# Start-up weight loads all issued from the sync queue, and tensor-engine warm-up matmuls before the attention and expert phases

A Trainium2 kernel in raw Bass, reviewed for correctness before it was run.

## The reference

~~~python
import numpy as np
import jax
import jax.numpy as jnp
def _softmax(x, axis=-1):
    return jax.nn.softmax(x, axis=axis)
def _gelu(x):
    return jax.nn.gelu(x, approximate=True)
def _silu(x):
    return jax.nn.silu(x)
def _sigmoid(x):
    return jax.nn.sigmoid(x)
def _layernorm(x, axis=-1, eps=1e-05):
    m = jnp.mean(x, axis=axis, keepdims=True)
    v = jnp.var(x, axis=axis, keepdims=True)
    return (x - m) / jnp.sqrt(v + eps)
def _scatter_add(tgt, idx, src, axis=0):
    return tgt.at[idx].add(src)
def _segment_sum(src, seg, n):
    return jax.ops.segment_sum(src, seg, n)
kernel_name = 'mk_decoder_preln_d1_seqx_r8_860fb2'
def setup_inputs(seed: int=0):
    np.random.seed(seed)
    _w = jnp.asarray
    def _rec_inputs():
        import jax
        import jax.numpy as jnp
        _rk = jax.random.key(seed)
        x = -0.000125 + 0.9999 * jax.random.normal(jax.random.fold_in(_rk, 1), (32, 64, 256), jnp.float32)
        _lenS = 64 - jax.random.randint(jax.random.fold_in(_rk, 7), (32,), 0, max(1, 64 // 4) + 1, jnp.int32)
        _lenS2 = 64 - jax.random.randint(jax.random.fold_in(_rk, 8), (32,), 0, max(1, 64 // 4) + 1, jnp.int32)
        _ctx_2048P = jax.random.normal(jax.random.fold_in(_rk, 11), (32, 16, 256), jnp.float32)
        _ctx_2048c = jax.random.dirichlet(jax.random.fold_in(_rk, 511), 0.3 * jnp.ones((16,), jnp.float32), (32, 64))
        _ctx_2048t = jnp.einsum('bsk,bkd->bsd', _ctx_2048c, _ctx_2048P)
        _ctx_2048t = _ctx_2048t * jax.lax.rsqrt(jnp.mean(jnp.square(_ctx_2048t)) + 1e-12) * 0.953939
        ctx_2048 = -0.000514642 + 1.00011 * (_ctx_2048t + 0.3 * jax.random.normal(jax.random.fold_in(_rk, 611), (32, 64, 256), jnp.float32))
        _validS = jnp.arange(64)[None, :] < _lenS[:, None]
        _validS2 = jnp.arange(64)[None, :] < _lenS2[:, None]
        _causal = jnp.tril(jnp.ones((64, 64), dtype=bool))
        mask_BxS2_bk0 = jnp.logical_not(jnp.broadcast_to(_validS2[:, :], (32, 64)))
        return (x, ctx_2048, mask_BxS2_bk0)
    x, ctx_2048, mask_BxS2_bk0 = _rec_inputs()
    def _L0_attn_setup():
        import jax, jax.numpy as jnp
        import numpy as np
        NUM_HEADS = 16
        key = jax.random.key(seed)
        k1, k2, k3 = jax.random.split(key, 3)
        B, S, H = (2, 256, 256)
        x = jax.random.normal(k1, (B, S, H), dtype=jnp.float32)
        lim_qkv = (6.0 / (H + 3 * H)) ** 0.5
        lim_out = (6.0 / (H + H)) ** 0.5
        Wqkv = jax.random.uniform(k2, (3 * H, H), jnp.float32, -lim_qkv, lim_qkv)
        bqkv = jnp.zeros((3 * H,), jnp.float32)
        Wout = jax.random.uniform(k3, (H, H), jnp.float32, -lim_out, lim_out)
        bout = jnp.zeros((H,), jnp.float32)
        return {'x': x, 'Wqkv': Wqkv, 'bqkv': bqkv, 'Wout': Wout, 'bout': bout}
    _L0_attn_all = _L0_attn_setup()
    _L0_attn_in = {k: v for k, v in _L0_attn_all.items() if k in ('Wqkv', 'bqkv', 'Wout', 'bout')}
    del _L0_attn_all
    def _L0_xattn_setup():
        import jax, jax.numpy as jnp
        import numpy as np
        H = 256
        NH = 16
        HD = H // NH
        EPS = 1e-06
        def rmsnorm(x, w, eps=EPS):
            var = jnp.mean(x * x, axis=-1, keepdims=True)
            return x * jax.lax.rsqrt(var + eps) * w
        key = jax.random.key(seed)
        ks = jax.random.split(key, 9)
        B, L, M = (4, 512, 32)
        s = 1.0 / np.sqrt(H)
        return {'hidden_states': jax.random.normal(ks[0], (B, L, H), dtype=jnp.float32), 'memory_tokens': jax.random.normal(ks[1], (B, M, H), dtype=jnp.float32), 'memory_mask': jax.random.randint(ks[2], (B, M), 0, 2).astype(bool), 'norm_w': jnp.ones((H,), dtype=jnp.float32), 'wq': jax.random.normal(ks[3], (H, H), dtype=jnp.float32) * s, 'wk': jax.random.normal(ks[4], (H, H), dtype=jnp.float32) * s, 'wv': jax.random.normal(ks[5], (H, H), dtype=jnp.float32) * s, 'wo': jax.random.normal(ks[6], (H, H), dtype=jnp.float32) * s, 'wg': jax.random.normal(ks[7], (H, H), dtype=jnp.float32) * s}
    _L0_xattn_all = _L0_xattn_setup()
    _L0_xattn_in = {k: v for k, v in _L0_xattn_all.items() if k in ('norm_w', 'wq', 'wk', 'wv', 'wo', 'wg')}
    del _L0_xattn_all
    def _L0_ffn_setup():
        import jax, jax.numpy as jnp
        import numpy as np
        D_MODEL = 256
        D_FF = 176
        N_EXPERTS = 6
        TOP_K = 2
        B, S = (8, 512)
        key = jax.random.key(seed)
        ks = jax.random.split(key, 6)
        x = jax.random.normal(ks[0], (B, S, D_MODEL), dtype=jnp.float32)
        W1 = jax.random.normal(ks[1], (N_EXPERTS, D_MODEL, D_FF), dtype=jnp.float32) * 0.02
        b1 = jax.random.normal(ks[2], (N_EXPERTS, D_FF), dtype=jnp.float32) * 0.02
        W2 = jax.random.normal(ks[3], (N_EXPERTS, D_FF, D_MODEL), dtype=jnp.float32) * 0.02
        b2 = jax.random.normal(ks[4], (N_EXPERTS, D_MODEL), dtype=jnp.float32) * 0.02
        gate_W = jax.random.normal(ks[5], (N_EXPERTS, D_MODEL), dtype=jnp.float32) * 0.02
        return {'x': x, 'gate_W': gate_W, 'W1': W1, 'b1': b1, 'W2': W2, 'b2': b2}
    _L0_ffn_all = _L0_ffn_setup()
    _L0_ffn_in = {k: v for k, v in _L0_ffn_all.items() if k in ('gate_W', 'W1', 'b1', 'W2', 'b2')}
    del _L0_ffn_all
    return {'x': x, 'ctx_2048': ctx_2048, 'mask_BxS2_bk0': mask_BxS2_bk0, 'L0_attn_Wqkv': _L0_attn_in['Wqkv'], 'L0_attn_bqkv': _L0_attn_in['bqkv'], 'L0_attn_Wout': _L0_attn_in['Wout'], 'L0_attn_bout': _L0_attn_in['bout'], 'L0_xattn_norm_w': _L0_xattn_in['norm_w'], 'L0_xattn_wq': _L0_xattn_in['wq'], 'L0_xattn_wk': _L0_xattn_in['wk'], 'L0_xattn_wv': _L0_xattn_in['wv'], 'L0_xattn_wo': _L0_xattn_in['wo'], 'L0_xattn_wg': _L0_xattn_in['wg'], 'L0_ffn_gate_W': _L0_ffn_in['gate_W'], 'L0_ffn_W1': _L0_ffn_in['W1'], 'L0_ffn_b1': _L0_ffn_in['b1'], 'L0_ffn_W2': _L0_ffn_in['W2'], 'L0_ffn_b2': _L0_ffn_in['b2']}
def reference(x, ctx_2048, mask_BxS2_bk0, L0_attn_Wqkv, L0_attn_bqkv, L0_attn_Wout, L0_attn_bout, L0_xattn_norm_w, L0_xattn_wq, L0_xattn_wk, L0_xattn_wv, L0_xattn_wo, L0_xattn_wg, L0_ffn_gate_W, L0_ffn_W1, L0_ffn_b1, L0_ffn_W2, L0_ffn_b2):
    import jax
    import jax.numpy as jnp
    def _L0_attn_ref(x, Wqkv, bqkv, Wout, bout):
        import jax, jax.numpy as jnp
        import numpy as np
        NUM_HEADS = 16
        B, S, H = x.shape
        nh = NUM_HEADS
        hd = H // nh
        qkv = jnp.einsum('bsh,oh->bso', x, Wqkv) + bqkv
        q, k, v = jnp.split(qkv, 3, axis=-1)
        q = q.reshape(B, S, nh, hd).transpose(0, 2, 1, 3)
        k = k.reshape(B, S, nh, hd).transpose(0, 2, 1, 3)
        v = v.reshape(B, S, nh, hd).transpose(0, 2, 1, 3)
        scale = hd ** (-0.5)
        scores = jnp.einsum('bhqd,bhkd->bhqk', q, k) * scale
        causal = jnp.triu(jnp.ones((S, S), dtype=bool), k=1)
        scores = jnp.where(causal, -jnp.inf, scores)
        attn = jax.nn.softmax(scores, axis=-1)
        out = jnp.einsum('bhqk,bhkd->bhqd', attn, v)
        out = out.transpose(0, 2, 1, 3).reshape(B, S, H)
        return jnp.einsum('bsh,oh->bso', out, Wout) + bout
    def _L0_xattn_ref(hidden_states, memory_tokens, memory_mask, norm_w, wq, wk, wv, wo, wg):
        import jax, jax.numpy as jnp
        import numpy as np
        H = 256
        NH = 16
        HD = H // NH
        EPS = 1e-06
        def rmsnorm(x, w, eps=EPS):
            var = jnp.mean(x * x, axis=-1, keepdims=True)
            return x * jax.lax.rsqrt(var + eps) * w
        B, L, C = hidden_states.shape
        M = memory_tokens.shape[1]
        scale = HD ** (-0.5)
        x = rmsnorm(hidden_states, norm_w)
        q = (x @ wq.T).reshape(B, L, NH, HD)
        k = (memory_tokens @ wk.T).reshape(B, M, NH, HD)
        v = (memory_tokens @ wv.T).reshape(B, M, NH, HD)
        attn = jnp.einsum('blhd,bmhd->bhlm', q, k) * scale
        attn = jnp.where(memory_mask[:, None, None, :], attn, -jnp.inf)
        attn = jax.nn.softmax(attn, axis=-1)
        attn = jnp.nan_to_num(attn, nan=0.0)
        out = jnp.einsum('bhlm,bmhd->blhd', attn, v).reshape(B, L, C)
        out = out @ wo.T
        gate = jax.nn.sigmoid(x @ wg.T)
        return gate * out
    def _L0_ffn_ref(x, gate_W, W1, b1, W2, b2):
        import jax, jax.numpy as jnp
        import numpy as np
        D_MODEL = 256
        D_FF = 176
        N_EXPERTS = 6
        TOP_K = 2
        B, S = (8, 512)
        gate_logits = jnp.einsum('bd,ed->be', x.mean(axis=1), gate_W)
        gate_probs = jax.nn.softmax(gate_logits, axis=-1)
        topk_vals, topk_idx = jax.lax.top_k(gate_probs, TOP_K)
        topk_vals = topk_vals / topk_vals.sum(axis=-1, keepdims=True)
        W1g = W1[topk_idx]
        b1g = b1[topk_idx]
        W2g = W2[topk_idx]
        b2g = b2[topk_idx]
        h = jnp.einsum('bsd,bkdf->bksf', x, W1g) + b1g[:, :, None, :]
        h = jax.nn.gelu(h, approximate=False)
        eo = jnp.einsum('bksf,bkfd->bksd', h, W2g) + b2g[:, :, None, :]
        return jnp.einsum('bk,bksd->bsd', topk_vals, eo)
    x = x + _L0_attn_ref(_layernorm(x, axis=-1), L0_attn_Wqkv, L0_attn_bqkv, L0_attn_Wout, L0_attn_bout)
    x = x + _L0_xattn_ref(_layernorm(x, axis=-1), ctx_2048, mask_BxS2_bk0, L0_xattn_norm_w, L0_xattn_wq, L0_xattn_wk, L0_xattn_wv, L0_xattn_wo, L0_xattn_wg)
    x = x + _L0_ffn_ref(_layernorm(x, axis=-1), L0_ffn_gate_W, L0_ffn_W1, L0_ffn_b1, L0_ffn_W2, L0_ffn_b2)
    return x
_drawn_inputs = setup_inputs
def setup_inputs(seed=0):
    import zlib
    import numpy as np
    out = dict(_drawn_inputs(seed))
    spreads = {'L0_attn_bqkv': (0.0, 0.1), 'L0_attn_bout': (0.0, 0.1), 'L0_xattn_norm_w': (1.0, 0.2)}
    factors = {'L0_ffn_b1': 28.432, 'L0_ffn_b2': 4.395}
    for name, (base, spread) in spreads.items():
        noise = np.random.default_rng([zlib.crc32(name.encode()), seed]).standard_normal(out[name].shape)
        drawn = base * np.exp(spread * noise) if base else spread * noise
        out[name] = jnp.asarray(drawn.astype(out[name].dtype))
    for name, factor in factors.items():
        out[name] = (out[name] * factor).astype(out[name].dtype)
    return out
~~~

## The kernel before

This version passed the check below.

Parts that the change does not touch are left out, as marked.

~~~python
from contextlib import ExitStack
import numpy as np
import concourse.bass as bass
from concourse import mybir
ALU = mybir.AluOpType
ACT = mybir.ActivationFunctionType
AX = mybir.AxisListType
F32 = mybir.dt.float32
U32 = mybir.dt.uint32
U8 = mybir.dt.uint8
B, S, H = 32, 64, 256
NH, HD = 16, 16
E, F, TOPK = 6, 176, 2
P = 128
KC = H // P
BT = P // S
T = B // BT
HP = NH // 2
HQ = P // (2 * HD)
FH = F // 2
VW = HD + 1
SELF, CROSS = 0, 1
HIDDEN = -1e30
FLOOR = -1e29
LN_EPS, RMS_EPS = 1e-5, 1e-6
C_IDENT = 0
C_CAUSAL = C_IDENT + P
C_HEADS = C_CAUSAL + S
C_IOTA = C_HEADS + 2 * S
C_TILE = C_IOTA + E
C_SPREAD = C_TILE + T
C_END = C_SPREAD + P
def shape_constants():
    c = np.zeros((P, C_END), np.float32)
    p = np.arange(P)
    c[:, C_IDENT:C_IDENT + P] = np.eye(P)
    c[:, C_CAUSAL:C_CAUSAL + S] = np.where(np.arange(S)[None] > (p % S)[:, None], HIDDEN, 0.0)
    for odd in range(2):
        c[:, C_HEADS + odd * S:C_HEADS + (odd + 1) * S] = ((p // HD % 2 == odd) * HD ** -0.5)[:, None]
    c[:, C_IOTA:C_IOTA + E] = np.arange(E)
    c[:B, C_TILE:C_TILE + T] = (p[:B, None] // BT == np.arange(T)[None])
    c[:B, C_SPREAD:C_SPREAD + P] = (p[:B, None] % BT == (p // S)[None])
    return c
def decoder_layer(nc, x, ctxT, hidden, consts, wqkvT, bqk_cols, bv_cols, woutT, bout, nw_cols, wqT, wkT, wvT, woT, wgT,
                  gateT, w1, b1, w2, b2, out):
    ctx = ExitStack()
    with ctx:
        def sb(name, shape, dt=F32):
            return ctx.enter_context(nc.sbuf_tensor(name, shape, dt))
        def sem(name):
            return ctx.enter_context(nc.semaphore(name))
        bank = [ctx.enter_context(nc.psum_tensor(f"bank{i}", [P, 512], F32)) for i in range(8)]
        X = sb("X", [P, T, H])
        const = sb("const", [P, C_END])
        ident = const[:, C_IDENT:C_IDENT + P]
        causal = const[:, C_CAUSAL:C_CAUSAL + S]
        heads = const[:, C_HEADS:C_HEADS + 2 * S].rearrange("p (h q) -> p h q", h=2)
        ones = sb("ones", [P, P])
        minus_half = sb("minus_half", [P, 1])
        ln_eps = sb("ln_eps", [P, 1])
# ... lines 61 to 63 left out
        bqk = sb("bqk", [P, 2 * KC])
        bv = sb("bv", [P, 2])
        bout_row = sb("bout_row", [1, H])
        wo_sb = [sb("wout_sb", [P, 2, H]), sb("wo_sb", [P, 2, H])]
        nw = sb("nw", [P, KC])
        wx = {n: sb(f"w{n}_sb", [P, KC, H]) for n in "qkvg"}
        bvb = sb("bvb", [P, 2, P])
        bias_rows = sb("bias_rows", [P, H])
        cT = [sb(f"cT{i}", [P, KC, P]) for i in range(2)]
        hid8 = sb("hid8", [P, B * S], U8)
        hide = sb("hide", [P, B * S])
        six0 = sb("six0", [P, 6])
# ... lines 76 to 124 left out
        res = [sb(f"res{i}", [P, H]) for i in range(2)]
        x_in0, x_in1, c_in, qkv_in, w_in, cross_in, ffn_in = (
            sem(n) for n in ("x_in0", "x_in1", "c_in", "qkv_in", "w_in", "cross_in", "ffn_in"))
        ctx_in = [sem(f"ctx_in{i}") for i in range(2)]
        setup_pool, setup_dve, setup_act, bias_mm, bias_b, bias_ready = (
            sem(n) for n in ("setup_pool", "setup_dve", "setup_act", "bias_mm", "bias_b", "bias_ready"))
        six0_ready, mv0_ready, factor0 = sem("six0_ready"), sem("mv0_ready"), sem("factor0")
        six1_ready, mv1_ready = sem("six1_ready"), sem("mv1_ready")
# ... lines 133 to 162 left out
        N_C, N_W, N_CROSS, N_FFN = 2, 6, 4, 6
# ... lines 164 to 172 left out
        def attention_steps(eng, step):
# ... lines 174 to 177 left out
            with eng.Fori(3, T - 2, 2) as j:
                step(j, 1, SELF, SELF, SELF, SELF)
                step(j + 1, 0, SELF, SELF, SELF, SELF)
            step(T - 1, 1, CROSS, SELF, SELF, SELF)
            step(T, 0, CROSS, CROSS, SELF, SELF)
            step(T + 1, 1, CROSS, CROSS, CROSS, SELF)
            step(T + 2, 0, CROSS, CROSS, CROSS, CROSS)
            step(T + 3, 1, CROSS, CROSS, CROSS, CROSS)
            step(T + 4, 0, CROSS, CROSS, CROSS, CROSS)
            with eng.Fori(T + 5, 2 * T - 2, 2) as j:
                step(j, 1, CROSS, CROSS, CROSS, CROSS)
                step(j + 1, 0, CROSS, CROSS, CROSS, CROSS)
            step(2 * T - 1, 1, None, CROSS, CROSS, CROSS)
            step(2 * T, 0, None, None, CROSS, CROSS)
            step(2 * T + 1, 1, None, None, None, CROSS)
            step(2 * T + 2, 0, None, None, None, None)
            step(2 * T + 3, 1, None, None, None, None)
        def z_tile(j, lc, behind):
            if not isinstance(j, int):
                return j - behind - T if lc == CROSS else None
            return j - behind - T if 0 <= j - behind - T < T else None
        def expert_steps(eng, step):
            step(-1, 1, True, False, False, False)
            step(0, 0, True, True, False, False)
            step(1, 1, True, True, True, False)
            step(2, 0, True, True, True, True)
            step(3, 1, True, True, True, True)
            with eng.Fori(4, T - 3, 2) as j:
                step(j, 0, True, True, True, True)
                step(j + 1, 1, True, True, True, True)
            step(T - 2, 0, True, True, True, True)
            step(T - 1, 1, False, True, True, True)
            step(T, 0, False, False, True, True)
            step(T + 1, 1, False, False, False, True)
        def expert_of(eng, t, b, k):
            return eng.value_load(irow[0:1, bass.ds(t * (BT * TOPK) + (b * TOPK + k), 1)], min_val=0, max_val=E - 1)
        def w1_of(e):
            return w1_sb[:, bass.ds(e, 1), :, :].rearrange("p e c f -> p (e c f)")
        def w2_of(e):
            return w2_sb[:, bass.ds(e, 1), :, :].rearrange("p e a h -> p (e a h)")
        block = ctx.enter_context(nc.Block())
        @block.sync
        def _(sp):
            xt = x.rearrange("(t p) h -> p t h", p=P)
            sp.dma_start(X[:, 0:2, :], xt[:, 0:2, :]).then_inc(x_in0, 16)
            sp.dma_start(wqkv_sb[:], wqkvT.rearrange("(c p) o -> p c o", p=P)).then_inc(qkv_in, 16)
            sp.dma_start(X[:, 2:T, :], xt[:, 2:T, :]).then_inc(x_in1, 16)
            sp.dma_start(wo_sb[SELF][:], woutT).then_inc(w_in, 16)
            sp.dma_start(wx["q"][:], wqT.rearrange("(c p) o -> p c o", p=P)).then_inc(w_in, 16)
            sp.dma_start(wx["g"][:], wgT.rearrange("(c p) o -> p c o", p=P)).then_inc(w_in, 16)
            def step(j, i, ln, la, lb, lc):
                if la == CROSS:
                    if not isinstance(j, int) or j > T + 1:
                        sp.wait_ge(v_done, j - 1)
                    sp.dma_start(cT[i][:], ctxT.rearrange("(c p) n -> p c n", p=P)[:, :, bass.ds((j - T) * P, P)]
                                 ).then_inc(ctx_in[i], 16)
                if isinstance(j, int) and j == T:
                    sp.dma_start(w1_sb[:], w1.rearrange("e (c p) f -> p e c f", p=P)).then_inc(ffn_in, 16)
                    sp.dma_start(w2_sb[0:FH, :, :, :], w2.rearrange("e (a p) h -> p e a h", p=FH)).then_inc(ffn_in, 16)
                    for a in range(2):
                        sp.dma_start(w2_sb[FH:FH + 1, :, a, :], b2.rearrange("(q e) h -> q e h", q=1)).then_inc(ffn_in, 16)
                    sp.dma_start(b1_sb[:], b1).then_inc(ffn_in, 16)
                    sp.dma_start(gw_sb[:], gateT.rearrange("(c p) e -> p c e", p=P)).then_inc(ffn_in, 16)
            attention_steps(sp, step)
            sp.wait_ge(index_ready, 1)
            sp.dma_start(irow[:], i8[:, 0:TOPK]).then_inc(irow_in, 16)
            sp.wait_ge(irow_in, 16)
            sp.wait_ge(ffn_in, 16 * N_FFN)
            def expert_step(j, i, ahead, load, up, down):
                if load:
                    reached(sp, y_done, j - 1)
                    for k in range(TOPK):
                        sp.dma_start(w2c[i][:, 1, k, :], w2_of(expert_of(sp, j, 1, k))).then_inc(w2_in[i], 16)
                if down:
                    sp.wait_ge(res_ready, j - 1)
                    sp.dma_start(out[bass.ds((j - 2) * P, P), :], res[i][:]).then_inc(stored[i], 16)
            expert_steps(sp, expert_step)
            for i in range(2):
                sp.wait_ge(stored[i], 16 * (T // 2))
        @block.gpsimd
        def _(pool):
            pool.memset(minus_half[:], -0.5).then_inc(setup_pool, 1)
            pool.memset(ln_eps[:], LN_EPS).then_inc(setup_pool, 1)
            pool.memset(rms_eps[:], RMS_EPS).then_inc(setup_pool, 1)
            pool.memset(kd[:], 0.0).then_inc(setup_pool, 1)
            for i in range(2):
# ... lines 264 to 269 left out
            def step(j, i, ln, la, lb, lc):
# ... lines 271 to 276 left out
                def less_max(c):
                    t = j - 1
                    maxima = held(pool, t + 1)
                    if lb == CROSS:
                        alone(pool, setup_pool)
                    pool.wait_ge(mx_ready[c], maxima)
                    if lb == CROSS:
                        pool.tensor_scalar(mx[c][:], mx[c][:], FLOOR, None, ALU.max).then_inc(mx_kept[c], 1)
                        pool.wait_ge(mx_kept[c], t - T + 1)
                    s3 = sm[c][:].rearrange("p h b k -> p (h b) k")
                    pool.tensor_tensor(s3, s3, mx[c][:].unsqueeze(2).to_broadcast([P, BT * HQ, S]), ALU.subtract
                                       ).then_inc(less[c], 1)
                if lb is not None:
# ... lines 290 to 310 left out
                        pool.wait_ge(chain, per * u + 2)
                        pool.tensor_tensor(a, r, f, ALU.mult).then_inc(chain, 1)
                        pool.wait_ge(chain, per * u + 3)
                        pool.tensor_tensor(a, a, f, ALU.mult).then_inc(chain, 1)
                        pool.wait_ge(chain, per * u + 4)
                        pool.tensor_tensor(a, a, rms_eps[:], ALU.add).then_inc(chain, 1)
                        pool.wait_ge(chain, per * u + 5)
                        pool.tensor_tensor(a, a, minus_half[:], ALU.pow).then_inc(chain, 1)
                        pool.wait_ge(chain, per * u + 6)
                        pool.tensor_tensor(f, f, a, ALU.mult).then_inc(chain, 1)
                    alone(pool, setup_pool)
                    pool.wait_ge(chain, per * u + per)
                    pool.tensor_copy(tile_of(mf[lc + 1], u), mv1[:, 0:3:2]).then_inc(mf_ready[lc + 1], 1)
            attention_steps(pool, step)
            def expert_step(j, i, ahead, load, up, down):
                if ahead:
                    n = j + 1
                    alone(pool, setup_pool)
                    reached(pool, h_done, j)
                    first = isinstance(j, int) and j == -1
                    if first:
                        pool.wait_ge(zT_ready, T)
                    pool.tensor_copy(zt[1 - i][:], zT[:, :, bass.ds(n * P, P)]).then_inc(zt_kept, 1)
                    if first:
                        pool.wait_ge(irow_in, 16)
                        pool.wait_ge(ffn_in, 16 * N_FFN)
                    if not first:
                        for k in range(TOPK):
                            ins = pool.tensor_copy(w1c[1 - i][:, 1, k, :], w1_of(expert_of(pool, n, 1, k)))
                        ins.then_inc(w1_second, 1)
            expert_steps(pool, expert_step)
        @block.scalar
        def _(act):
            act.dma_start(const[:], consts).then_inc(c_in, 16)
            act.dma_start(bqk[:], bqk_cols).then_inc(c_in, 16)
            act.dma_start(bv[:], bv_cols).then_inc(w_in, 16)
            act.dma_start(nw[:], nw_cols).then_inc(w_in, 16)
            act.dma_start(bout_row[:], bout.rearrange("(a h) -> a h", a=1)).then_inc(w_in, 16)
            act.dma_start(hid8[:], hidden.rearrange("(a n) -> a n", a=1).to_broadcast([P, B * S])).then_inc(cross_in, 16)
            act.dma_start(wx["k"][:], wkT.rearrange("(c p) o -> p c o", p=P)).then_inc(cross_in, 16)
            act.dma_start(wx["v"][:], wvT.rearrange("(c p) o -> p c o", p=P)).then_inc(cross_in, 16)
            act.dma_start(wo_sb[CROSS][:], woT).then_inc(cross_in, 16)
            act.wait_ge(setup_pool, 1)
            act.activation(mx[0][:, 0:1], minus_half[:], ACT.Exp).then_inc(setup_act, 1)
            def step(j, i, ln, la, lb, lc):
                if isinstance(j, int) and j == 0:
                    act.wait_ge(c_in, 16 * N_C)
                    act.wait_ge(setup_pool, 10)
                if isinstance(j, int) and j == 2:
                    act.wait_ge(bias_mm, 1)
                    act.copy(bias_rows[:], bank[3][:, 0:H]).then_inc(bias_ready, 1)
                if lc is not None:
                    t = j - 2
                    for c in range(KC):
                        act.wait_ge(t_done[c], t + 1)
                        reached(act, pv_done, t)
                        act.copy(pT[c][:].rearrange("p h q -> p (h q)"), bank[c][:]).then_inc(pT_ready[c], 1)
                def keys(layer, t, c):
                    if c == 0:
                        act.wait_ge(k_done, t + 1)
                        act.wait_ge(v_done, t + 1)
                    reached(act, s_done[c], t)
                    for r in range(HQ):
                        rows = slice(r * 2 * HD, (r + 1) * 2 * HD)
                        k = bank[7][rows, c * P:(c + 1) * P]
                        if layer == SELF:
                            ins = act.activation(kd[rows, c, r, :], k, ACT.Identity, bias=bqk[rows, KC + c:KC + c + 1])
                        else:
                            ins = act.copy(kd[rows, c, r, :], k)
                    ins.then_inc(kd_ready[c], 1)
                if lb is not None:
                    keys(lb, j - 1, 1)
                if la is not None:
                    act.wait_ge(x_done, j + 1)
                    reached(act, v_done, j)
                    if la == CROSS:
                        reached(act, g_done, j - T)
                    if z_tile(j, lc, 4) is not None:
# ... lines 389 to 391 left out
                if tz is not None:
                    alone(act, setup_dve)
                    act.wait_ge(zt_done, tz + 1)
                    act.copy(zT[:, :, bass.ds(tz * P, P)], bank[2][:, H:2 * H].rearrange("p (c t) -> p c t", c=KC)
# ... lines 396 to 414 left out
                if la is not None:
# ... lines 416 to 419 left out
                    ins.then_inc(v_ready, 1)
                if la == CROSS:
                    act.wait_ge(g_done, j - T + 1)
                    reached(act, gate_done, j - T - 1)
# ... lines 424 to 429 left out
            def expert_step(j, i, ahead, load, up, down):
# ... lines 431 to 442 left out
                if ahead:
                    alone(act, setup_dve)
                    reached(act, h_done, j)
                    for k in range(TOPK):
# ... lines 447 to 450 left out
        def _(dve):
            dve.memset(ones[:], 1.0).then_inc(setup_dve, 1)
            for k in range(TOPK):
                dve.memset(hT[k][:], 1.0).then_inc(setup_dve, 1)
            dve.memset(logit[:], HIDDEN).then_inc(setup_dve, 1)
            dve.memset(prob[:], -1.0).then_inc(setup_dve, 1)
            dve.wait_ge(setup_dve, 5)
            def fold():
                dve.wait_ge(w_in, 16 * N_W)
                for h in range(2):
                    ins = dve.tensor_scalar(bvb[:, h, :], ones[:], bv[:, h:h + 1], None, ALU.mult)
                ins.then_inc(bias_b, 1)
                for n in "qg":
                    for c in range(KC):
                        ins = dve.tensor_scalar(wx[n][:, c, :], wx[n][:, c, :], nw[:, c:c + 1], None, ALU.mult)
                ins.then_inc(bias_b, 1)
            def step(j, i, ln, la, lb, lc):
                if isinstance(j, int) and j == 1:
                    fold()
                def entering_stats():
                    n = j + 1
                    alone(dve, setup_dve)
                    if isinstance(j, int) and j < 2:
                        dve.wait_ge(*((x_in1, 16) if n > 1 else (x_in0, 16)))
                    reached(dve, mv0_ready, n)
                    dve.bn_stats(six0[:], tile_of(X, n)).then_inc(six0_ready, 1)
                def entering_mean():
                    n = j + 1
                    n1 = held(dve, n + 1)
                    alone(dve, setup_dve)
                    dve.wait_ge(six0_ready, n1)
                    reached(dve, xn_ready, n)
                    dve.bn_aggr(mv0[:, 0:2], six0[:]).then_inc(mv0_ready, 1)
                if isinstance(j, int) and j == T:
                    dve.wait_ge(cross_in, 16 * N_CROSS)
                    dve.tensor_scalar(hide[:], hid8[:], -1.0, -HIDDEN, ALU.add, ALU.mult).then_inc(setup_dve, 1)
                    dve.wait_ge(setup_dve, 6)
                def mask_and_max(c):
                    t = j - 1
# ... lines 490 to 492 left out
                    if lb == SELF:
                        m = causal.unsqueeze(1).to_broadcast([P, BT, S])
                    else:
                        m = hide[:, bass.ds((t - T) * P, P)].rearrange("p (b k) -> p b k", b=BT)
                    dve.tensor_tensor(sm[c][:].rearrange("p h b k -> p b h k"), scores,
                                      m.unsqueeze(2).to_broadcast([P, BT, HQ, S]), ALU.add).then_inc(masked[c], 1)
                    dve.wait_ge(masked[c], t + 1)
                    dve.tensor_reduce(mx[c][:], sm[c][:].rearrange("p h b k -> p (h b) k"), AX.X, ALU.max
# ... lines 501 to 503 left out
                if lc is not None:
                    t = j - 2
                    O = bank[3][:, 0:HP * BT * VW].rearrange("p (h b d) -> p h b d", h=HP, b=BT)
# ... lines 507 to 516 left out
                    dve.tensor_tensor(on[:].rearrange("p b h d -> p h b d"), O[:, :, :, 0:HD],
                                      rinv[:].unsqueeze(3).to_broadcast([P, HP, BT, HD]), ALU.mult).then_inc(on_ready, 1)
                def queries():
                    if isinstance(j, int) and j == 0:
# ... lines 521 to 523 left out
                    if la == SELF:
                        for c in range(KC):
                            for b in range(BT):
                                qc = bank[6][:, c * P + b * S:c * P + (b + 1) * S].unsqueeze(1).to_broadcast([P, 2, S])
                                ins = dve.scalar_tensor_tensor(out=qm[:, c, b, :, :], in0=qc, scalar=bqk[:, c:c + 1],
                                                               in1=heads, op0=ALU.add, op1=ALU.mult)
                    else:
                        qc = bank[6][:, 0:H].rearrange("p (n q) -> p n q", q=S)
                        ins = dve.tensor_tensor(qm[:].rearrange("p c b h q -> p (c b) h q"),
                                                qc.unsqueeze(2).to_broadcast([P, KC * BT, 2, S]),
                                                heads.unsqueeze(1).to_broadcast([P, KC * BT, 2, S]), ALU.mult)
                    ins.then_inc(q_ready, 1)
                if ln == SELF:
# ... lines 537 to 565 left out
                if tz is not None:
                    alone(dve, setup_dve)
                    dve.wait_ge(zT_ready, tz + 1)
                    zt = zT[:, :, bass.ds(tz * P, P)].rearrange("p c (b s) -> p c b s", b=BT)
                    dve.tensor_reduce(zsum[:, :, bass.ds(tz * BT, BT)], zt, AX.X, ALU.add).then_inc(zs_ready, 1)
                if lc is not None:
# ... lines 572 to 578 left out
                    else:
# ... lines 580 to 583 left out
                        dve.tensor_tensor(xt, gated[:], xt, ALU.add).then_inc(x_ready, 1)
                    alone(dve, setup_dve)
                    dve.wait_ge(x_ready, t + 1)
                    dve.bn_stats(six1[:], xt).then_inc(six1_ready, 1)
                    if lc == SELF:
                        alone(dve, setup_dve)
                        reached(dve, mf_ready[1], t)
                    else:
# ... lines 592 to 620 left out
            dve.wait_ge(gate_dve, 11)
            dve.tensor_tensor(ctile[:], const[0:B, C_TILE:C_TILE + T].unsqueeze(2).to_broadcast([B, T, TOPK]),
                              cw[:].unsqueeze(1).to_broadcast([B, T, TOPK]), ALU.mult).then_inc(gate_dve, 1)
            dve.wait_ge(gate_pe, 2)
            dve.tensor_copy(pickT[:].rearrange("e k b -> e (k b)"), bank[5][0:E, 0:TOPK * B]).then_inc(gate_dve, 1)
# ... lines 626 to 636 left out
            def expert_step(j, i, ahead, load, up, down):
                if up:
                    t = j - 1
                    for k in range(TOPK):
                        bias = b1s[:, bass.ds(t * BT, BT), k, :].rearrange("p b a -> p a b")
                        dve.wait_ge(ht_done[k], t + 1)
                        reached(dve, hT_ready[k], t)
                        dve.tensor_tensor(hb[k][:].rearrange("p a (b t) -> p a b t", b=BT),
                                          bank[2 + k][0:FH, 0:2 * P].rearrange("p (a b t) -> p a b t", b=BT, t=S),
                                          bias.unsqueeze(3).to_broadcast([FH, 2, BT, S]), ALU.add).then_inc(hb_ready[k], 1)
                if down:
                    t = j - 2
                    ct = tile_of(ctok, t)
                    dve.wait_ge(y_done, t + 1)
                    reached(dve, res_ready, t)
                    y = bank[4 + i]
                    dve.scalar_tensor_tensor(out=part[:], in0=y[:, 0:H], scalar=ct[:, 0:1], in1=tile_of(X, t),
                                             op0=ALU.mult, op1=ALU.add).then_inc(part_ready, 1)
                    dve.wait_ge(part_ready, t + 1)
                    if not isinstance(j, int) or j > 3:
                        dve.wait_ge(stored[i], 8 * (t - i))
                    dve.scalar_tensor_tensor(out=res[i][:], in0=y[:, H:2 * H], scalar=ct[:, 1:2], in1=part[:],
                                             op0=ALU.mult, op1=ALU.add).then_inc(res_ready, 1)
                if load:
                    alone(dve, setup_dve)
                    reached(dve, y_done, j - 1)
                    for k in range(TOPK):
                        ins = dve.tensor_copy(w2c[i][:, 0, k, :], w2_of(expert_of(dve, j, 0, k)))
                    ins.then_inc(w2_dve, 1)
            expert_steps(dve, expert_step)
        @block.tensor
        def _(pe):
            def constant_output():
                pe.wait_ge(w_in, 16 * N_W)
                pe.wait_ge(bias_b, 2)
                pe.matmul(bank[3][:, 0:H], ones[0:1, :], bout_row[:], start=True, stop=False)
                for h in range(2):
                    ins = pe.matmul(bank[3][:, 0:H], bvb[:, h, :], wo_sb[SELF][:, h, :], start=False, stop=(h == 1))
                ins.then_inc(bias_mm, 1)
            pe.wait_ge(c_in, 16 * N_C)
            def step(j, i, ln, la, lb, lc):
                if lc is not None:
                    t = j - 2
                    for c in range(KC):
                        pe.wait_ge(pr_ready[c], t + 1)
                        reached(pe, pT_ready[c], t)
                        for r in range(HQ):
                            ins = pe.transpose(bank[c][:, r * P:(r + 1) * P], pr[c][:, r, :, :].rearrange("p b k -> p (b k)"), ident)
                        ins.then_inc(t_done[c], 1)
                if la is not None:
                    pe.wait_ge(xn_ready, j + 1)
                    reached(pe, oT_ready, j - 2)
                    for c in range(KC):
                        ins = pe.transpose(bank[2][:, c * P:(c + 1) * P], xn[:, c * P:(c + 1) * P], ident)
                    ins.then_inc(x_done, 1)
                tz = z_tile(j, lc, 4)
                if tz is not None:
                    pe.wait_ge(z_ready, tz + 1)
                    reached(pe, zT_ready, tz)
                    for c in range(KC):
                        ins = pe.transpose(bank[2][:, H + c * P:H + (c + 1) * P], zn[:, c * P:(c + 1) * P], ident)
                    ins.then_inc(zt_done, 1)
                def scores(c):
                    t = j - 1
                    if c == 0:
                        pe.wait_ge(q_ready, t + 1)
                    pe.wait_ge(kd_ready[c], t + 1)
                    reached(pe, masked[c], t)
                    for b in range(BT):
                        ins = pe.matmul(bank[4 + c][:, b * HQ * S:(b + 1) * HQ * S], qm[:, c, b, :, :].rearrange("p h q -> p (h q)"),
                                        kd[:, c, :, b * S:(b + 1) * S], start=True, stop=True)
                    ins.then_inc(s_done[c], 1)
                if lb is not None:
                    scores(0)
                if lc is not None:
# ... lines 712 to 716 left out
                    for c in range(KC):
                        pe.wait_ge(pT_ready[c], t + 1)
                        for r in range(HQ):
                            for h in range(2):
                                hp = c * HQ + r
                                ins = pe.matmul(bank[3][h * S:(h + 1) * S, hp * BT * VW:(hp + 1) * BT * VW],
                                                pT[c][:, r, h * S:(h + 1) * S],
                                                vd[i][:, 2 * hp + h, :, :].rearrange("p b d -> p (b d)"), start=True, stop=True)
                    ins.then_inc(pv_done, 1)
                if lb is not None:
# ... lines 727 to 737 left out
                def queries():
                    reached(pe, q_ready, j)
                    if la == CROSS:
                        reached(pe, th_ready, j - T)
                    for o in range(KC):
# ... lines 743 to 746 left out
                if la is not None:
                    if isinstance(j, int) and j == 0:
                        pe.wait_ge(qkv_in, 16)
                    if isinstance(j, int) and j == T:
                        pe.wait_ge(cross_in, 16 * N_CROSS)
                    wq, wk = (wqkv_sb[:, :, 0:H], wqkv_sb[:, :, H:2 * H]) if la == SELF else (wx["q"][:], wx["k"][:])
                    wv = wqkv_sb[:, :, 2 * H:3 * H] if la == SELF else wx["v"][:]
                    source = xnT[:] if la == SELF else cT[i][:]
                    pe.wait_ge(xT_ready, j + 1)
                    if la == CROSS:
                        pe.wait_ge(ctx_in[i], 8 * (j - (T + i)) + 16)
                    reached(pe, kd_ready[1], j)
# ... lines 759 to 763 left out
                    ins.then_inc(k_done, 1)
                    if la == CROSS:
                        queries()
                        if lc is not None:
# ... lines 768 to 770 left out
                    ins.then_inc(v_done, 1)
                if lc is not None and la != CROSS:
                    outputs_transposed()
                if la == SELF:
                    queries()
                if lc is not None:
                    pe.wait_ge(oT_ready, t + 1)
                    for h in range(2):
                        ins = pe.matmul(bank[3][:, 0:H], oT[:, h, :, :].rearrange("p b q -> p (b q)"), wo_sb[lc][:, h, :],
                                        start=(h == 0), stop=(h == 1))
                    ins.then_inc(wo_done, 1)
                if la == CROSS:
                    pe.wait_ge(q_ready, j + 1)
                    for c in range(KC):
                        ins = pe.matmul(bank[6][:, H:2 * H], xnT[:, c, :], wx["g"][:, c, :], start=(c == 0), stop=(c == KC - 1))
                    ins.then_inc(g_done, 1)
                if isinstance(j, int) and j == 1:
                    constant_output()
            attention_steps(pe, step)
            pe.wait_ge(zs_ready, T)
            pe.wait_ge(ffn_in, 16 * N_FFN)
            for c in range(KC):
                ins = pe.matmul(bank[4][0:B, 0:E], zsum[:, c, :], gw_sb[:, c, :], start=(c == 0), stop=(c == KC - 1))
            ins.then_inc(gate_pe, 1)
            pe.wait_ge(gate_dve, 12)
            for k in range(TOPK):
                ins = pe.transpose(bank[5][0:E, k * B:(k + 1) * B], pick[:, k, :], ident[0:B, 0:B])
            ins.then_inc(gate_pe, 1)
            pe.matmul(bank[4][:, 0:T * TOPK], const[0:B, C_SPREAD:C_SPREAD + P], ctile[:].rearrange("p t k -> p (t k)"),
                      start=True, stop=True).then_inc(gate_pe, 1)
            pe.wait_ge(gate_dve, 13)
            for a in range(2):
                ins = pe.matmul(bank[6][0:FH, a * TOPK * B:(a + 1) * TOPK * B], b1_sb[:, a * FH:(a + 1) * FH],
                                pickT[:].rearrange("e k b -> e (k b)"), start=True, stop=True)
            ins.then_inc(gate_pe, 1)
            def expert_step(j, i, ahead, load, up, down):
                if up:
                    t = j - 1
                    pe.wait_ge(hs_ready, t + 1)
                    for k in range(TOPK):
                        reached(pe, hb_ready[k], t)
                        for a in range(2):
                            ins = pe.transpose(bank[2 + k][0:FH, a * P:(a + 1) * P], hs[:, k * 2 + a, :], ident)
                        ins.then_inc(ht_done[k], 1)
                if load:
                    pe.wait_ge(zt_kept, j + 1)
                    pe.wait_ge(w1_first, j + 1)
                    if isinstance(j, int) and j == 0:
                        pe.wait_ge(w1_start, 1)
                    else:
                        pe.wait_ge(w1_second, j)
                    reached(pe, hs_ready, j - 1)
                    for k in range(TOPK):
                        for c in range(KC):
                            for b in range(BT):
                                ins = pe.matmul(bank[i][b * S:(b + 1) * S, k * F:(k + 1) * F], zt[i][:, c, b * S:(b + 1) * S],
                                                w1c[i][:, b, k, c * F:(c + 1) * F], start=(c == 0), stop=(c == KC - 1))
                    ins.then_inc(h_done, 1)
                if up:
                    if isinstance(j, int) and j == 1:
                        pe.wait_ge(gate_dve, 15)
                    pe.wait_ge(w2_dve, t + 1)
                    pe.wait_ge(w2_in[1 - i], 8 * TOPK * (t - (1 - i)) + 16 * TOPK)
                    reached(pe, res_ready, t - 1)
                    for k in range(TOPK):
                        pe.wait_ge(hT_ready[k], t + 1)
                        for a in range(2):
                            for b in range(BT):
                                rows = FH + 1 if a == 0 else FH
                                ins = pe.matmul(bank[5 - i][b * S:(b + 1) * S, k * H:(k + 1) * H],
                                                hT[k][0:rows, a, b * S:(b + 1) * S],
# ... lines 842 to 844 left out
def kernel(x, ctx_2048, mask_BxS2_bk0, L0_attn_Wqkv, L0_attn_bqkv, L0_attn_Wout, L0_attn_bout, L0_xattn_norm_w,
# ... lines 846 to 854 left out
    arrays = {
        "x": np.ascontiguousarray(np.asarray(x).reshape(B * S, H)),
        "ctxT": turned(np.asarray(ctx_2048).reshape(B * S, H)),
        "hidden": np.ascontiguousarray(np.asarray(mask_BxS2_bk0)).reshape(B * S),
        "consts": shape_constants(),
        "wqkvT": turned(L0_attn_Wqkv),
        "bqk_cols": np.ascontiguousarray(bqkv[0:2 * H].reshape(2 * KC, P).T),
        "bv_cols": np.ascontiguousarray(bqkv[2 * H:].reshape(HP, 2, HD).transpose(0, 2, 1).reshape(P, 2)),
        "woutT": by_heads(L0_attn_Wout),
        "bout": np.ascontiguousarray(L0_attn_bout),
        "nw_cols": np.ascontiguousarray(np.asarray(L0_xattn_norm_w).reshape(KC, P).T),
        "wqT": turned(L0_xattn_wq),
        "wkT": turned(L0_xattn_wk),
        "wvT": turned(L0_xattn_wv),
        "woT": by_heads(L0_xattn_wo),
        "wgT": turned(L0_xattn_wg),
        "gateT": turned(L0_ffn_gate_W),
# ... lines 872 to 877 left out
    args = [nc.dram_tensor(n, a.shape, mybir.dt.from_np(a.dtype), kind="ExternalInput").ap() for n, a in arrays.items()]
    out = nc.dram_tensor("out", (B * S, H), F32, kind="ExternalOutput").ap()
# ... lines 880 to 883 left out
~~~

## The change

The change takes seven start-up loads off the scalar engine's instruction stream and issues them from the sync engine, so the scalar engine reaches its activation work sooner. It also adds short runs of throwaway matmuls on the tensor engine, ten at the start while the first inputs are loading and eight after the gate computation. These are meant to raise the array's clock, or keep it from dropping, before the dense work begins. The throwaway products go to a PSUM bank that holds nothing live at either point.

~~~diff
--- before.py
+++ after.py
@@ -19,8 +19,9 @@
 HQ = P // (2 * HD)
 FH = F // 2
 VW = HD + 1
 SELF, CROSS = 0, 1
+WARM_START, WARM_EXPERTS = 10, 8
 HIDDEN = -1e30
 FLOOR = -1e29
 LN_EPS, RMS_EPS = 1e-5, 1e-6
 C_IDENT = 0
@@ -224,8 +225,15 @@
             sp.dma_start(X[:, 2:T, :], xt[:, 2:T, :]).then_inc(x_in1, 16)
             sp.dma_start(wo_sb[SELF][:], woutT).then_inc(w_in, 16)
             sp.dma_start(wx["q"][:], wqT.rearrange("(c p) o -> p c o", p=P)).then_inc(w_in, 16)
             sp.dma_start(wx["g"][:], wgT.rearrange("(c p) o -> p c o", p=P)).then_inc(w_in, 16)
+            sp.dma_start(bv[:], bv_cols).then_inc(w_in, 16)
+            sp.dma_start(nw[:], nw_cols).then_inc(w_in, 16)
+            sp.dma_start(bout_row[:], bout.rearrange("(a h) -> a h", a=1)).then_inc(w_in, 16)
+            sp.dma_start(hid8[:], hidden.rearrange("(a n) -> a n", a=1).to_broadcast([P, B * S])).then_inc(cross_in, 16)
+            sp.dma_start(wx["k"][:], wkT.rearrange("(c p) o -> p c o", p=P)).then_inc(cross_in, 16)
+            sp.dma_start(wx["v"][:], wvT.rearrange("(c p) o -> p c o", p=P)).then_inc(cross_in, 16)
+            sp.dma_start(wo_sb[CROSS][:], woT).then_inc(cross_in, 16)
             def step(j, i, ln, la, lb, lc):
                 if la == CROSS:
                     if not isinstance(j, int) or j > T + 1:
                         sp.wait_ge(v_done, j - 1)
@@ -342,15 +350,8 @@
         @block.scalar
         def _(act):
             act.dma_start(const[:], consts).then_inc(c_in, 16)
             act.dma_start(bqk[:], bqk_cols).then_inc(c_in, 16)
-            act.dma_start(bv[:], bv_cols).then_inc(w_in, 16)
-            act.dma_start(nw[:], nw_cols).then_inc(w_in, 16)
-            act.dma_start(bout_row[:], bout.rearrange("(a h) -> a h", a=1)).then_inc(w_in, 16)
-            act.dma_start(hid8[:], hidden.rearrange("(a n) -> a n", a=1).to_broadcast([P, B * S])).then_inc(cross_in, 16)
-            act.dma_start(wx["k"][:], wkT.rearrange("(c p) o -> p c o", p=P)).then_inc(cross_in, 16)
-            act.dma_start(wx["v"][:], wvT.rearrange("(c p) o -> p c o", p=P)).then_inc(cross_in, 16)
-            act.dma_start(wo_sb[CROSS][:], woT).then_inc(cross_in, 16)
             act.wait_ge(setup_pool, 1)
             act.activation(mx[0][:, 0:1], minus_half[:], ACT.Exp).then_inc(setup_act, 1)
             def step(j, i, ln, la, lb, lc):
                 if isinstance(j, int) and j == 0:
@@ -672,8 +673,13 @@
                 pe.matmul(bank[3][:, 0:H], ones[0:1, :], bout_row[:], start=True, stop=False)
                 for h in range(2):
                     ins = pe.matmul(bank[3][:, 0:H], bvb[:, h, :], wo_sb[SELF][:, h, :], start=False, stop=(h == 1))
                 ins.then_inc(bias_mm, 1)
+            def keep_busy(n):
+                for _ in range(n):
+                    pe.matmul(bank[7][:, 0:P], ones[:], ones[:], start=True, stop=True)
+            pe.wait_ge(setup_dve, 1)
+            keep_busy(WARM_START)
             pe.wait_ge(c_in, 16 * N_C)
             def step(j, i, ln, la, lb, lc):
                 if lc is not None:
                     t = j - 2
@@ -802,8 +808,9 @@
             for a in range(2):
                 ins = pe.matmul(bank[6][0:FH, a * TOPK * B:(a + 1) * TOPK * B], b1_sb[:, a * FH:(a + 1) * FH],
                                 pickT[:].rearrange("e k b -> e (k b)"), start=True, stop=True)
             ins.then_inc(gate_pe, 1)
+            keep_busy(WARM_EXPERTS)
             def expert_step(j, i, ahead, load, up, down):
                 if up:
                     t = j - 1
                     pe.wait_ge(hs_ready, t + 1)
~~~

## The check

The check is the build for the chip, then a run in the instruction-level simulator with its race detector on. The run must end, and the outputs must be finite and agree with the reference within bounds. The ways it can end:

A. it passes
B. a data race: two accesses to the same memory (SBUF, PSUM or DRAM) that nothing orders, a PSUM bank conflict among them
C. a semaphore race: a wait that different increments can meet, or an increment or clear that is not ordered with a wait and can change what the wait sees
D. deadlock or hang: instructions wait on each other for ever, whether the build finds the cycle, the simulator stops, or the run times out
E. NaN or inf turns up in an output or on the way
F. wrong values: finite, but they differ from the reference by more than the check allows
G. a read of memory that was never written or still holds another tile's data, or an access out of bounds
H. the build refuses the kernel: no space, an operand or instruction that the hardware rules do not allow, or a check of the builder such as low-precision accumulation
I. the chip stops the program with an error

## The review, before the run

**Warm-up at the start, bank 7.** `keep_busy(WARM_START)` writes `bank[7][:, 0:P]` ten times. The next user of that bank is the key matmul of tile 0, which is on the same engine. The PSUM page of the Trainium skill says matmuls complete in program order, so the later write wins. Each warm-up matmul has `start=True, stop=True`, so no accumulation group stays open. In the code shown, the scalar engine reads bank 7 only in `keys`, after `act.wait_ge(k_done, t + 1)` and `act.wait_ge(v_done, t + 1)`. Both come from matmuls issued after the warm-up, so no 128.0 can leak into a key and no read overlaps a warm-up write. The set-up code shown on the other engines touches no PSUM.

**Operand `ones`.** Its only writer is the first vector instruction, `dve.memset(ones[:], 1.0).then_inc(setup_dve, 1)`. The tensor engine now waits with `pe.wait_ge(setup_dve, 1)`. Four more memsets raise the same semaphore. They run on one in-order engine, so value 1 can only mean that `ones` is complete. The version that passed has the same shape: `act.wait_ge(setup_pool, 1)` for `minus_half`, with further pool memsets behind it. In the code shown, `ones` is only read afterwards (`fold`, `constant_output`), so the second warm-up sees the same data. The vector memset waits for nothing, so the new wait cannot close a cycle.

**Warm-up before the experts, bank 7.** This is the place that deserves the least trust, because the scalar engine read bank 7 through the whole attention phase. Its last read is `keys(lb, j - 1, 1)` for tile 2T-1, which raises `kd_ready[1]` to 2T. `scores(1)` on the tensor engine waits `kd_ready[1] >= t + 1 = 2T`, earlier in program order than the warm-up. The `c == 0` reads come earlier in the scalar stream.

The value eviction is partly in omitted lines and may also use bank 7. It is issued under `la` in step t, while `keys(lb, t, 1)` is issued in step t+1. It therefore precedes that last read on the same in-order engine. The existing guard `reached(pe, kd_ready[1], j)` before each new key write covers those earlier reads by the same ordering.

The gate matmuls shown use banks 4, 5 and 6. The expert phase uses `bank[i]`, `bank[2 + k]` and `bank[5 - i]`, so banks 0 to 5. Nothing reads bank 7 during or after the second warm-up, so a bank collision has no second party.

**Semaphore counts.** `w_in` now gets `wo_sb[SELF]`, `q`, `g`, `bv`, `nw` and `bout_row`, which is six loads or 96. The waits ask for `16 * N_W` = 96. `cross_in` gets `hid8`, `k`, `v` and `wo_sb[CROSS]`, which is four loads or 64, equal to `16 * N_CROSS`. `c_in` keeps two loads on the scalar queue. All these waits are for the full total, so no partial count is relied on. The warm-up matmuls raise nothing, so `gate_pe` still ends at 4.

**Moved loads.** Each destination is first written by its load. `bv`, `nw` and `bout_row` are read behind `w_in`, or `bias_b` which follows it. `hid8`, `wx["k"]`, `wx["v"]` and `wo_sb[CROSS]` are read behind `cross_in` at `j == T`. The visible scalar code reads none of them, so no ordering came from issuing them there. The loads are plain and uncast (`hid8` stays U8), and the sync queue may issue them.

**Hang.** The sync engine issues the seven loads without a wait, before `attention_steps`. More transfers are outstanding, but each is small: `hid8` is 128 rows of 2 KiB. That is far below the per-engine descriptor limit on the DMA page of the Trainium skill. The context loads only queue later.

**Shapes and numerics.** Both operands are [128, 128] F32 and the output is 128 fp32 columns of one bank. The values are finite and discarded. The real arithmetic is unchanged.

Chances: A 0.93, B 0.025, C 0.015, D 0.01, E 0.002, F 0.006, G 0.004, H 0.006, I 0.002.

Forecast: A

## The result

The version passed the check.

## Which parts matter

Each of these was run through the same check:

- the change without its part at lines 228 to 228 (from `def step(j, i, ln, la, lb, lc):`) of the kernel before: deadlocked ("DeadlockException: Deadlock detected! / simulate(): machine quiescent with 18 timeline(s) still parked — deadlock: /   core 0 I-1224: parked on SemWait { wait: SyncWait { sync_type: semaphore, id: 145, ant_name: Some("less0"), wait_mode: sem_ge_imm, wait_value: Some(1), wait_reg: None }, receive_overhead_ns: 8 }")
- the change without its part at lines 346 to 352 (from `act.dma_start(bv[:], bv_cols).then_inc(w_in, 16)`) of the kernel before: failed with a data race ("RaceCondition: Single-core race (core 0) / WRITE(bv) without proper synchronization with prior op WRITE(bv) that updates w_in to 16, but this WRITE only waited on w_in >= 0. Both are SDMA packets (numbered per (queue, engine) ring, over the whole run, in the order their producers registered them): prior is packets on HWDGE queue of Activation (qActDynamicHW) engines 0,1,2,3,4,5,6,7,8,9,10,11,12,13,14,15 (#2 on engine 0); current is packets on HWDGE queue of SP (qSPDynamicHW) engines 0,1,2,3,4,5,6,7,8,9,10,11,12,13,14,15 (#6 on engine 0): different DMA qu")

## Why

**The moved loads.** Two runs decide this half.

With the seven loads gone from the scalar engine and not added on sync, the kernel deadlocked with 18 timelines parked, the one printed being on `less0` at value 1. Reading the code explains it. `w_in` then receives only `wo_sb[SELF]`, `wx["q"]` and `wx["g"]`, which is 3 × 16 = 48. On the vector engine `fold()` is called at the top of step 1 and starts with `dve.wait_ge(w_in, 16 * N_W)`, which asks for 96.

`mask_and_max` is defined below that call in the same step, and there `t = j - 1 = 0`, so the first maxima sit behind the stuck wait. On the pool, `less_max` waits `pool.wait_ge(mx_ready[c], maxima)` before the subtract that raises `less[c]`. The waiter on `less0` is therefore downstream of the pool, and the pool is downstream of the vector engine. That engine waits for loads nobody issues. It is a missing increment, not a cycle.

With the loads left on both queues, the run failed with a data race: two writes of `bv`, one from the Activation queue and one from the SP queue, where the second "only waited on w_in >= 0". `w_in` would also have received three surplus loads, so 96 would no longer have meant that all six were in.

In the passing version each load is issued once. `w_in` gets 6 × 16 = 96, equal to `16 * N_W`. `cross_in` gets 4 × 16 = 64, equal to `16 * N_CROSS`. The waits ask for the whole total, so the issuing engine does not matter to them. The sync engine issues the loads before `attention_steps(sp, step)`, with no wait in front.

**First warm-up.** `keep_busy` reads `ones`, whose memset is the first vector instruction and raises `setup_dve` to 1. `pe.wait_ge(setup_dve, 1)` orders the read after it. The later memsets come from the same in-order engine, so value 1 cannot be met by one of them first. Dropping the wait would let the matmuls read `ones` before it is written (not run).

The products land in bank 7. The scalar engine's visible reads of that bank in `keys` follow `k_done` and `v_done`, raised by tensor instructions issued after the warm-up.

**Second warm-up.** Bank 7 was read by the scalar engine until the last key copies. In step 2T, `lb` is CROSS, so those are tile 2T-1 = 31. `scores(0)` in that step waits `kd_ready[0]` ≥ 32, and `scores(1)`, whose call is in left-out lines, waits `kd_ready[1]` ≥ 32.

A second guard stands nearer: `pe.wait_ge(zs_ready, T)`. The last `zsum` reduce waits for the scalar copy of the last z tile. By `z_tile(j, lc, 4)` that copy comes in step 2T+3, after the key copies in the scalar engine's order.

The visible gate and expert matmuls use banks 0 to 6, so nothing shown reads bank 7 afterwards. Had the throwaway product gone to bank 6, it would have fallen on the freshly written first-bias product there, before any wait for its reader (not run).

**Numbers.** The warm-ups raise no semaphore, so `gate_pe` still counts four. Each is a closed group with `start=True, stop=True`, and nothing shown uses its result.

**Not settled.** That the warm-ups and the new wait are harmless rests on the pass and on reading. Whether they save any time is not shown.

## On a chip

The pass leaves open whether ten and eight matmuls last long enough to raise the array's clock, and whether the clock stays up until the real work begins. The Trainium skill's page on TensorE and the clock gate says the release takes about 3.4 µs of sustained activity, measured in a free-running window, so the effect can vary from run to run. Nothing shown measures it for this kernel.

## The review in hindsight

The review forecast A, and the version passed. The deciding step for the loads was the count: "six loads or 96" against `16 * N_W`, and four loads or 64 against `16 * N_CROSS`. The two part-removed runs show that both sides of the move matter: one deadlocked without the new loads, the other raced on `bv` with the old ones kept.

For bank 7 the deciding step was naming the last scalar read, tile 2T-1, and the tensor wait on `kd_ready[1]` that precedes the second warm-up. The call `scores(1)` is in left-out lines, so that step leaned on the definition alone. The visible `pe.wait_ge(zs_ready, T)`, which stands before the gate matmuls, gives a further ordering through the scalar engine's last z copy, and the review did not use it. This is a small gap in the argument, not a wrong step.

## What to carry to other kernels

When loads move from one engine's queue to another, check that each is issued exactly once and that every semaphore total still equals its wait. A load issued nowhere parked the engines far downstream of the real cause, and a load issued on both queues raced with itself. For throwaway matmuls, find the last reader of the chosen PSUM bank and the wait that puts it before them, then the next real writer and the semaphore its reader waits on.
